# A change to a kernel

A Trainium2 kernel in Tile for eight cores. Each change is traced through the code before it is run; then its result is given, and at the end why.

## The inputs

From the reference program:

~~~python
kernel_name = 'mk_seq_postln_d1_jaxref_r4_8566f2'
~~~

The reference program's inputs, by name, type and shape, before any split over the cores:

~~~text
L0_attn_q: bfloat16 [4, 2048, 256]
L0_attn_in_proj_weight: bfloat16 [768, 256]
L0_attn_in_proj_bias: bfloat16 [768]
L0_attn_out_w: bfloat16 [256, 256]
L0_attn_out_b: bfloat16 [256]
L0_attn_rel_pe: bfloat16 [129, 16]
L0_ffn_Wr: bfloat16 [8, 256]
L0_ffn_Wqkv: bfloat16 [8, 256, 384]
L0_ffn_Wo: bfloat16 [8, 128, 256]
~~~

## The kernel

This version passes the check below. Parts that the changes do not touch are left out, as marked.

~~~python
import numpy as np
import ml_dtypes
import concourse.bass as bass
import concourse.tile as tile
from concourse import mybir
from concourse.kernels.custom_comms.mesh import (
    tile_mesh_allgather_device,
    tile_mesh_alltoall_device,
)
F32 = mybir.dt.float32
F16 = mybir.dt.float16
BF = mybir.dt.bfloat16
ACTF = mybir.ActivationFunctionType
OP = mybir.AluOpType
AX = mybir.AxisListType
GROUPS = [list(range(8))]
NB = 4
L = 2048
E = 256
PITCH = 384
DELAY = 5
def input_shard_spec():
    w = ("core_a", "core_b", "hbm")
    return {"L0_ffn_Wqkv": (w, None, None), "L0_ffn_Wo": (w, None, None)}
def _dump(name, ap):
    pass
def _host_constants():
    bf = ml_dtypes.bfloat16
    c = {}
    c["identb"] = np.eye(128, dtype=np.float32).astype(bf)
    c["nidentb"] = (-np.eye(128, dtype=np.float32)).astype(bf)
    c["identf"] = np.eye(128, dtype=np.float32)
    c["ident64"] = np.concatenate([np.eye(64)] * 2, 0).astype(np.float16)
    c["trib"] = np.triu(np.ones((128, 128), np.float32), 1).astype(bf)
    place = np.zeros((32, 2, 128), np.float32)
    psel = np.zeros((128, 64), np.float16)
    dmask = np.zeros((32, 2), np.float32)
    col = np.zeros((128, 2), np.float32)
    for r in range(32):
        for t in range(2):
# ... lines 41 to 51 left out
    c["iota256"] = np.tile(np.arange(256, dtype=np.float32), (128, 1)).astype(bf)
# ... lines 53 to 55 left out
    c["rope"] = np.concatenate([np.cos(ang), np.sin(ang)], -1).astype(np.float32).astype(bf)
    i = np.arange(128)
    c["causal"] = np.where(i[:, None] >= i[None], 0.0, -1e30).astype(np.float32)
    c["eye8"] = np.eye(8, dtype=np.float32)
    c["iota15"] = np.tile(np.arange(1, 16, dtype=np.float32), (128, 1))
    return c
PACKS = {
    "a32": (F32, ("identf", "cols", "place", "dmask")),
    "a16": (BF, ("identb", "nidentb", "psel", "ident64")),
    "b32": (F32, ("causal", "iota15")),
    "b16": (BF, ("trib", "iota256", "rope")),
}
class K:
    def __init__(self, tc, ins, out):
        self.tc, self.nc, self.ins, self.out = tc, tc.nc, ins, out
        self.cready = set()
    def setup(self):
        tc, nc, ins = self.tc, self.nc, self.ins
        cp = self.cp
        cc = _host_constants()
        self.pid = nc.sync.partition_id()
        pid = self.pid
        self.const = {}
        def load(pack, eng):
# ... lines 80 to 89 left out
            t = cp.tile(list(whole.shape), dt, name="c_" + pack)
# ... lines 91 to 95 left out
        self.xt0 = self.load_x(0)
        load("a16", nc.scalar)
        load("a32", nc.scalar)
        con = self.const
        self.identb, self.nidentb = con["identb"], con["nidentb"]
        self.psel, self.ident64 = con["psel"].bitcast(F16), con["ident64"].bitcast(F16)
        self.identf, self.cols = con["identf"], con["cols"]
        self.pgen = self.preps()
        for _ in range(5):
            next(self.pgen)
        place = con["place"][0:32, :].rearrange("p (a c) -> p a c", a=2)
        dmask = con["dmask"][0:32, :]
        wrow = self.sp.tile([32, 3, E], BF, name="wrow")
        ip = ins["L0_attn_in_proj_weight"].rearrange("(s r) e -> r s e", s=3)
        nc.sync.dma_start(out=wrow[:], in_=ip[bass.ds(pid * 32, 32), :, :])
        rel = self.sp.tile([128, 16], BF, name="rel")
        nc.scalar.dma_start(out=rel[:], in_=ins["L0_attn_rel_pe"][1:129, :])
        r0b = self.sp.tile([128, 16], BF, name="r0b")
        nc.scalar.dma_start(out=r0b[:], in_=ins["L0_attn_rel_pe"][0:1, :].broadcast_to([128, 16]))
        brow = self.sp.tile([32, 3], BF, name="brow")
# ... lines 116 to 118 left out
        brow2 = self.sp.tile([1, 3, 32], BF, name="brow2")
# ... lines 120 to 122 left out
        ones1 = self.sp.tile([1, 128], F32, name="ones1")
        nc.vector.memset(ones1[:], 1.0)
        self.W = cp.tile([128, 2, 96], BF, name="W")
        pv = self.psm("pv", BF)
# ... lines 127 to 132 left out
        drep = self.sp.tile([128, 2, 64], F32, name="drep")
# ... lines 134 to 142 left out
        th = self.sp.tile([128, 128], F16, name="th")
        self.T = cp.tile([128, 128], F16, name="T")
        nc.vector.tensor_scalar(out=th[:], in0=pt[:, 0:128], scalar1=maskk, scalar2=None, op0=OP.mult)
        nc.vector.tensor_tensor(out=self.T[:], in0=pt[:, 0:128], in1=th[:], op=OP.subtract)
        delta = self.sp.tile([32, 1], F32, name="delta")
        nc.vector.tensor_copy(out=delta[:], in_=pt[0:32, 127:128])
        dm = self.sp.tile([32, 4, 32], F32, name="dm")
        nc.vector.memset(dm[:], 0.0)
        nc.vector.tensor_scalar(out=dm[:, :, 0:2], in0=dmask.unsqueeze(1).broadcast_to([32, 4, 2]), scalar1=delta[:], scalar2=None, op0=OP.mult)
        wf = self.sp.tile([32, E], F32, name="wf")
        nc.vector.tensor_copy(out=wf[:], in_=wrow[:, 0, :])
        bfl = self.sp.tile([32, 3], F32, name="bfl")
# ... lines 155 to 158 left out
        self.WC = cp.tile([128, 2, 2, 32], BF, name="WC")
# ... lines 160 to 163 left out
        r0rep = self.sp.tile([1, 2, 64], F32, name="r0rep")
# ... lines 165 to 175 left out
        bq2 = self.sp.tile([1, 2, 32], F32, name="bq2")
# ... lines 177 to 179 left out
        self.bias = cp.tile([128, 3], F32, name="bias")
        nc.vector.tensor_copy(out=self.bias[:], in_=pb[:, 0:3])
        self.bqv = cp.tile([128, 64], F32, name="bqv")
        nc.vector.tensor_copy(out=self.bqv[:], in_=pb[:, 64:128])
        self.band = nc.dram_tensor("band", [4 * L * PITCH], F16)
        self.qk = nc.dram_tensor("qk", [2 * 64 * L], F16)
        self.aux = nc.dram_tensor("aux", [128 * 1024], F16)
        self.rr = [cp.tile([128, 2, 4, 384], F16, name=f"rr{h}") for h in range(2)]
        for t in self.rr:
            nc.gpsimd.memset(t[:, :, :, 0:128], 0.0)
        self.mexp = [cp.tile([128, 16, 32], BF, name=f"mexp{i}") for i in range(2)]
        for t in self.mexp:
            nc.gpsimd.memset(t[:], 0.0)
        self.KTb = [cp.tile([128, L], F16, name=f"KT{i}") for i in range(2)]
        self.QTb = [cp.tile([128, L], F16, name=f"QT{i}") for i in range(2)]
# ... lines 195 to 198 left out
        self.VT = [cp.tile([128, 16, 2, 33], F16, name=f"VT{i}") for i in range(2)]
# ... lines 200 to 203 left out
    def setup2(self):
        nc, ins, cp, load = self.nc, self.ins, self.cp, self.load
        pid = self.pid
        load("b32", nc.sync)
        load("b16", nc.sync)
        con = self.const
        self.trib, self.iota, self.causal, self.iota15 = con["trib"], con["iota256"], con["causal"], con["iota15"]
        self.rope = con["rope"].rearrange("p (t c) -> p t c", t=16)
        e8 = nc.inline_tensor(self.cc["eye8"], name="cst_eye8")
        self.emask = cp.tile([128, 8], F32, name="emask")
        nc.sync.dma_start(out=self.emask[:], in_=e8[bass.ds(pid, 1), :].broadcast_to([128, 8]))
        self.iotap = cp.tile([128, 2], F32, name="iotap")
        nc.vector.tensor_copy(out=self.iotap[:, 0:1], in_=self.cols[:, 1:2])
        nc.vector.tensor_scalar(out=self.iotap[:, 1:2], in0=self.cols[:, 1:2], scalar1=128.0, scalar2=None, op0=OP.add)
        self.onesb = cp.tile([128, 128], BF, name="onesb")
        nc.vector.memset(self.onesb[:], 1.0)
        self.nhalf = cp.tile([128, 1], F32, name="nhalf")
        nc.vector.memset(self.nhalf[:], -0.5)
        ow = self.sp.tile([128, 2, E], BF, name="ow")
# ... lines 223 to 227 left out
        self.OW = cp.tile([128, 2, E], F16, name="OW")
        nc.vector.tensor_copy(out=self.OW[:], in_=pt[:, 0:512].rearrange("p (j c) -> p j c", j=2))
        obr = cp.tile([1, E], BF, name="obr")
        nc.sync.dma_start(out=obr[:], in_=ins["L0_attn_out_b"][:].unsqueeze(0))
        self.obr = obr
        wr = self.sp.tile([8, E], BF, name="wr")
        nc.sync.dma_start(out=wr[:], in_=ins["L0_ffn_Wr"][:, :])
        wrf = self.sp.tile([8, E], F32, name="wrf")
# ... lines 236 to 239 left out
        self.WR = cp.tile([128, 2, 8], F32, name="WR")
        nc.vector.tensor_copy(out=self.WR[:], in_=pr[:, 0:16].rearrange("p (j c) -> p j c", j=2))
        sq = self.sp.tile([128, 2, 8], F32, name="sq")
        nc.vector.tensor_tensor(out=sq[:], in0=self.WR[:], in1=self.WR[:], op=OP.mult)
        onesf = self.sp.tile([128, 128], F32, name="onesf")
# ... lines 245 to 248 left out
        n8 = self.sp.tile([128, 8], F32, name="n8")
        nc.vector.tensor_tensor(out=n8[:], in0=pn[:, 0:8], in1=self.emask[:], op=OP.mult)
        n1 = self.sp.tile([128, 1], F32, name="n1")
        nc.vector.tensor_reduce(out=n1[:], in_=n8[:], op=OP.add, axis=AX.X)
        half = self.sp.tile([128, 1], F32, name="half")
        nc.vector.memset(half[:], 0.5)
        bnd = self.sp.tile([128, 1], F32, name="bnd")
        nc.gpsimd.tensor_tensor(out=bnd[:], in0=n1[:], in1=half[:], op=OP.pow)
        self.lo0 = cp.tile([128, 1], F32, name="lo0")
# ... lines 258 to 260 left out
        for k in range(6):
            s = cp.tile([128, 1], F32, name=f"step{k}")
            nc.vector.tensor_scalar(out=s[:], in0=self.lo0[:], scalar1=-2.0 / 16 ** (k + 1), scalar2=None, op0=OP.mult)
            iw = cp.tile([128, 15], F32, name=f"iw{k}")
# ... lines 265 to 267 left out
        self.th0 = cp.tile([128, 15], F32, name="th0")
        nc.vector.tensor_scalar(out=self.th0[:], in0=self.iw[0][:], scalar1=self.lo0[:], scalar2=None, op0=OP.add)
        self.wqkv = cp.tile([128, 2, 384], BF, name="wqkv")
        nc.sync.dma_start(out=self.wqkv[:], in_=ins["L0_ffn_Wqkv"][0].rearrange("(j p) c -> p j c", p=128))
        self.wo = cp.tile([128, E], BF, name="wo")
        nc.sync.dma_start(out=self.wo[:], in_=ins["L0_ffn_Wo"][0])
    def psm(self, name, dt=F32):
        return self.pm.tile([128, 512 if dt is F32 else 1024], dt, name=name, tag="misc")
    def preps(self):
        for b in range(NB):
            yield from self.prep(b)
    def load_x(self, b):
        xt = self.ap.tile([128, 16, E], BF, name="xtok", tag="xtok", bufs=1)
        for i in range(2):
            self.nc.sync.dma_start(out=xt[:, 8 * i : 8 * i + 8, :],
                                   in_=self.ins["L0_attn_q"][b, 1024 * i : 1024 * i + 1024].rearrange("(t p) e -> p t e", p=128))
        return xt
    def prep(self, b):
# ... lines 286 to 288 left out
        xT = ap.tile([128, 2, L], BF, name="xT", tag="xT", bufs=1)
# ... lines 290 to 299 left out
        KT, QT = self.KTb[b % 2], self.QTb[b % 2]
        self.KT[b], self.QT[b] = KT, QT
        HL = ap.tile([128, 2, 1024], F16, name="HL", tag="HL", bufs=1)
        H = HL[:, 0, :]
# ... lines 304 to 321 left out
        ext = self.wp.tile([128, 2], F16, name="ext", tag="ext")
        for i, op in enumerate((OP.max, OP.min)):
            e1 = self.wp.tile([128, 512], F16, name="e1", tag="e1", bufs=1)
# ... lines 325 to 327 left out
            e2 = self.wp.tile([128, 1], F32, name="e2", tag="e2")
# ... lines 329 to 334 left out
        ex2 = self.wp.tile([128, 2, 32], F32, name="ex2", tag="ex2")
        nc.vector.tensor_copy(out=ex2[:], in_=pe[:, 0:128].rearrange("p (a t c) -> p a t c", a=2, t=2)[:, :, 1, :])
        exb = self.wp.tile([128, 2, 32], F32, name="exb", tag="exb")
# ... lines 338 to 340 left out
        VT = self.VT[b % 2]
        mexp = self.mexp[b % 2]
        for i in range(2):
# ... lines 344 to 348 left out
            qv = self.wp.tile([128, 8, 64], F32, name="qv", tag="qv", bufs=1)
# ... lines 350 to 355 left out
            g1 = self.wp.tile([128, 8, 32], F32, name="g1", tag="g1", bufs=1)
            g2 = self.wp.tile([128, 8, 32], F32, name="g2", tag="g2", bufs=1)
# ... lines 358 to 360 left out
            gm = self.wp.tile([128, 8, 2], F32, name="gm", tag="gm")
# ... lines 362 to 373 left out
        A = ap.tile([128, 2, 512], F16, name="A", tag="A", bufs=1)
# ... lines 375 to 384 left out
        for m in range(4):
            C = self.C[b][m] = ap.tile([128, 2, 8, 320], F16, name="C", tag="C", bufs=4)
            for h in range(2):
                rr = self.rr[h]
                p = self.psm("prr")
                for t in range(4):
                    tt = 4 * m + t
                    nc.tensor.matmul(p[:, 128 * t : 128 * t + 128], QT[64 * h : 64 * h + 48, 128 * tt : 128 * tt + 128], self.T[64 * h : 64 * h + 48, :],
                                     start=(t == 0), stop=True, skip_group_check=True)
                pv = p[:].rearrange("p (t c) -> p t c", t=4)
                hi, lo = (rr[:, s, :, 128:256] for s in range(2))
                if b == 0:
                    nc.vector.tensor_copy(out=hi, in_=pv)
                    nc.vector.tensor_tensor(out=lo, in0=pv, in1=hi, op=OP.subtract)
                else:
                    r32 = self.wp.tile([128, 4, 128], F32, name="r32", tag="r32")
                    nc.scalar.copy(out=r32[:], in_=pv)
                    nc.gpsimd.tensor_copy(out=hi, in_=r32[:])
                    nc.gpsimd.tensor_tensor(out=lo, in0=r32[:], in1=hi, op=OP.subtract)
                    yield
                yield
                for s in range(2):
                    nc.vector.tensor_copy(out=rr[:, s, :, 256:384], in_=rr[:, s, :, 255:256].broadcast_to([128, 4, 128]))
                base = (4 * h + m) * 1024 * PITCH
                nc.sync.dma_start(out=bass.AP(band, base + w0, [[PITCH, 128], [128 * PITCH, 8], [1, 384 - w0]]),
                                  in_=rr[:, :, :, w0:384].rearrange("p s t c -> p (s t) c"))
                self.cready.add((b, m)) if h else None
                nc.sync.dma_start(out=C[64 * h : 64 * h + 64].rearrange("p s t c -> p (s t) c"),
                                  in_=bass.AP(band, base + 63, [[PITCH - 1, 64], [64 * PITCH, 16], [1, 320]]))
                yield
    def scores(self, b, m, k):
        nc = self.nc
        KT, QT, C = self.KT[b], self.QT[b], self.C[b]
        S = self.pst.tile([128, 2, 512], F32, name="S", tag="S")
# ... lines 419 to 425 left out
        for x, (sl, rows) in enumerate(mms):
# ... lines 427 to 437 left out
        P = self.pp.tile([128, 1024], F16, name="P", tag="P")
        nc.scalar.activation(out=P[:], in_=S[:].rearrange("p h q -> p (h q)"), func=ACTF.Exp)
        return P
    def values(self, b, m, k, P, first, last):
        nc = self.nc
        VT = self.VT[b % 2]
        if first:
            self.acc = [self.pa.tile([128, 512], F32, name=f"acc{r}", tag=f"acc{r}") for r in range(2)]
        for h in range(2):
            for qb in range(4):
                for r in range(2):
                    c0 = (qb * 2 + h) * 33
                    nc.tensor.matmul(self.acc[r][:, c0 : c0 + 33], P[64 * r : 64 * r + 64, 512 * h + 128 * qb : 512 * h + 128 * qb + 128],
                                     VT[64 * r : 64 * r + 64, k, h, :], start=(first and h == 0 and qb == 0), stop=True, skip_group_check=True)
        if not last:
            return
        if m % 2 == 0:
            self.osend[b, m // 2] = self.ap.tile([128, 8, 32], F32, name="osend", tag="osend")
        osend = self.osend[b, m // 2]
        t0 = self.wp.tile([128, 264], F32, name="t0", tag="t0")
        nc.vector.tensor_copy(out=t0[:], in_=self.acc[0][:, 0:264])
        t1 = self.wp.tile([128, 4, 2, 33], F32, name="t1", tag="t1")
        nc.vector.tensor_tensor(out=t1[:].rearrange("p a b c -> p (a b c)"), in0=self.acc[1][:, 0:264], in1=t0[:], op=OP.add)
        rl = self.wp.tile([128, 4, 2, 1], F32, name="rl", tag="rl")
        nc.vector.reciprocal(out=rl[:], in_=t1[:, :, :, 32:33])
        nc.vector.tensor_tensor(out=t1[:, :, :, 0:16], in0=t1[:, :, :, 0:16], in1=t1[:, :, :, 16:32], op=OP.add)
        so = 4 * (m % 2)
        nc.vector.tensor_tensor(out=osend[:, so : so + 4, :].rearrange("p a (h d) -> p a h d", h=2), in0=t1[:, :, :, 0:16],
                                in1=rl[:].broadcast_to([128, 4, 2, 16]), op=OP.mult)
    def main(self):
        pend = []
        for b in range(NB):
            n = 0
            for m in range(4):
                bandk = [k for k in range(16) if 4 * m - 1 <= k <= 4 * m + 4]
                order = [k for k in range(16) if k not in bandk] + bandk
                for i, k in enumerate(order):
                    P = self.scores(b, m, k)
                    done = None
                    if len(pend) == 2:
                        v = pend.pop(0)
                        self.values(*v)
                        if v[-1]:
                            done = v[:2]
                    pend.append((b, m, k, P, i == 0, i == 15))
                    yield b, n, done
                    n += 1
        for v in pend:
            self.values(*v)
    def layernorm(self, y, out):
        nc, wp = self.nc, self.wp
        st = wp.tile([128, 6], F32, name="bnst", tag="bnst")
        nc.vector.bn_stats(out=st[:], in_=y)
        mv = wp.tile([128, 2], F32, name="bnmv", tag="bnmv")
        nc.vector.bn_aggr(out=mv[:], in_=st[:])
        ve = wp.tile([128, 1], F32, name="bnve", tag="bnve")
        nc.vector.tensor_scalar(out=ve[:], in0=mv[:, 1:2], scalar1=1e-5, scalar2=None, op0=OP.add)
        rs = wp.tile([128, 1], F32, name="bnrs", tag="bnrs")
        nc.gpsimd.tensor_tensor(out=rs[:], in0=ve[:], in1=self.nhalf[:], op=OP.pow)
        nc.vector.tensor_scalar(out=out, in0=y, scalar1=mv[:, 0:1], scalar2=rs[:], op0=OP.subtract, op1=OP.mult)
    def post_x(self, b, a):
        nc, tc, fp, wp = self.nc, self.tc, self.fp, self.wp
        orecv = fp.tile([128, 8, 32], F32, name="orecv", tag="orecv")
        tile_mesh_alltoall_device(tc, orecv[:], self.osend[b, a][:], replica_groups=GROUPS)
        x0 = fp.tile([128, E], BF, name="x0", tag="x0")
        src = self.ins["L0_attn_q"][b].rearrange("(r p) e -> r p e", p=128)
        nc.sync.dma_start(out=x0[:], in_=src[bass.ds(self.pid + 8 * a, 1)].rearrange("o p e -> (o p) e"))
        for _ in range(DELAY):
            yield
        p = self.psm("po")
        for j in range(2):
            nc.tensor.transpose(p[:, 128 * j : 128 * j + 128], orecv[:, 4 * j : 4 * j + 4, :].rearrange("p r c -> p (r c)"), self.identf)
        oh = wp.tile([128, 256], F16, name="oh", tag="oh")
        ol = wp.tile([128, 256], F16, name="ol", tag="ol")
        nc.vector.tensor_copy(out=oh[:], in_=p[:, 0:256])
        nc.vector.tensor_tensor(out=ol[:], in0=p[:, 0:256], in1=oh[:], op=OP.subtract)
        yield
        p = self.psm("pj")
        for i, o in enumerate((oh, ol)):
            for j in range(2):
                nc.tensor.matmul(p[:, 0:256], o[:, 128 * j : 128 * j + 128], self.OW[:, j, :], start=(i == 0 and j == 0), stop=False)
        nc.tensor.matmul(p[:, 0:256], self.onesb[0:1, :], self.obr[:], start=False, stop=True)
        y = wp.tile([128, E], F32, name="y", tag="y")
        nc.vector.tensor_tensor(out=y[:], in0=p[:, 0:256], in1=x0[:], op=OP.add)
        x = fp.tile([128, E], F32, name="xown", tag="xown", bufs=4)
        self.layernorm(y[:], x[:])
        self.xown[b, a] = x
        yield
        p = self.psm("pxt")
        for j in range(2):
            nc.tensor.transpose(p[:, 128 * j : 128 * j + 128], x[:, 128 * j : 128 * j + 128], self.identf)
        xf = wp.tile([128, 256], F32, name="xf", tag="xf")
        nc.vector.tensor_copy(out=xf[:], in_=p[:, 0:256])
        snd = fp.tile([128, 136], F32, name="xsend", tag="xsend")
        nc.vector.tensor_copy(out=snd[:, 0:128].bitcast(BF), in_=x[:])
        yield
        p = self.psm("plg")
        for j in range(2):
            nc.tensor.matmul(p[:, 0:8], xf[:, 128 * j : 128 * j + 128], self.WR[:, j, :], start=(j == 0), stop=(j == 1))
        nc.vector.tensor_copy(out=snd[:, 128:136], in_=p[:, 0:8])
        xall = fp.tile([128, 8, 136], F32, name="xall", tag="xall")
        tile_mesh_allgather_device(tc, xall[:], snd[:], "R p f -> S p R f", replica_groups=GROUPS)
        self.xall[b, a] = xall
        for _ in range(DELAY if a else 1):
            yield
    def post_f(self, b):
        nc, tc, fp, wp = self.nc, self.tc, self.fp, self.wp
        xall = [self.xall[b, a] for a in range(2)]
        last = b == NB - 1
        lg = wp.tile([128, 16, 8], F32, name="lg", tag="lg")
        for a in range(2):
            nc.vector.tensor_tensor(out=lg[:, 8 * a : 8 * a + 8, :], in0=xall[a][:, :, 128:136],
                                    in1=self.emask[:].unsqueeze(1).broadcast_to([128, 8, 8]), op=OP.mult)
        v = wp.tile([128, 16], F32, name="v", tag="v")
        nc.vector.tensor_reduce(out=v[:], in_=lg[:], op=OP.add, axis=AX.X)
        lo, th = self.lo0, self.th0
        for k in range(6):
            ge = wp.tile([128, 15, 16], F32, name="ge", tag="ge")
            nc.vector.tensor_tensor(out=ge[:], in0=v[:].unsqueeze(1).broadcast_to([128, 15, 16]), in1=th[:].unsqueeze(2).broadcast_to([128, 15, 16]), op=OP.is_ge)
            ct = wp.tile([128, 15], BF, name="ct", tag="ct")
# ... lines 558 to 563 left out
            if k < 5:
                nxt = wp.tile([128, 15], F32, name="nxt", tag="nxt")
                nc.vector.tensor_scalar(out=nxt[:], in0=self.iw[k + 1][:], scalar1=lo[:], scalar2=None, op0=OP.add)
            ok = wp.tile([128, 15], F32, name="ok", tag="ok")
            n = wp.tile([128, 1], F32, name="nok", tag="nok")
            nc.vector.tensor_scalar(out=ok[:], in0=p[:, 0:15], scalar1=256.0, scalar2=0.0, op0=OP.is_ge, op1=OP.add, accum_out=n[:])
            if k < 5:
                th = wp.tile([128, 15], F32, name="thr", tag="thr")
                nc.vector.scalar_tensor_tensor(out=th[:], in0=n[:].broadcast_to([128, 15]), scalar=self.steps[k][:], in1=nxt[:], op0=OP.mult, op1=OP.add)
            lo2 = wp.tile([128, 1], F32, name="lo", tag="lo")
            nc.vector.scalar_tensor_tensor(out=lo2[:], in0=n[:], scalar=self.steps[k][:], in1=lo[:], op0=OP.mult, op1=OP.add)
            lo = lo2
        sel = wp.tile([128, 16], BF, name="sel", tag="sel")
        nc.vector.tensor_scalar(out=sel[:], in0=v[:], scalar1=lo[:], scalar2=None, op0=OP.is_ge)
        inc = wp.tile([128, 16], F32, name="inc", tag="inc")
        nc.vector.tensor_tensor_scan(out=inc[:], data0=self.onesf16[:], data1=sel[:], initial=0.0, op0=OP.mult, op1=OP.add)
        exc = wp.tile([128, 16], BF, name="exc", tag="exc")
# ... lines 581 to 583 left out
        nc.tensor.matmul(p[:, 0:16], self.trib, sel[:], start=True, stop=False)
        nc.tensor.matmul(p[:, 0:16], self.onesb[:], exc[:], start=False, stop=True)
        sl = wp.tile([128, 16], F32, name="sl", tag="sl")
        nc.vector.scalar_tensor_tensor(out=sl[:], in0=p[:, 0:16], scalar=1.0, in1=sel[:], op0=OP.add, op1=OP.mult)
        nc.vector.tensor_scalar(out=sl[:], in0=sl[:], scalar1=-1.0, scalar2=None, op0=OP.add)
        slb = fp.tile([128, 8, 2], BF, name="slb", tag="slb")
        nc.vector.tensor_copy(out=slb[:], in_=sl[:].rearrange("p (a r) -> p r a", a=2))
        slr = fp.tile([128, 8, 2], BF, name="slr", tag="slr")
        tile_mesh_alltoall_device(tc, slr[:], slb[:], replica_groups=GROUPS)
        yield
        rg = wp.tile([128, 16, 2], BF, name="rg", tag="rg")
        nc.vector.tensor_copy(out=rg[:, :, 0], in_=v[:])
        nc.vector.tensor_tensor(out=rg[:, :, 1], in0=v[:], in1=rg[:, :, 0], op=OP.subtract)
        Sel = fp.tile([128, 16, 256], BF, name="Sel", tag="big")
        for q in range(16):
            (nc.vector if last or q % 2 else nc.gpsimd).tensor_scalar(out=Sel[:, q, :], in0=self.iota, scalar1=sl[:, q : q + 1], scalar2=None, op0=OP.is_equal)
            if q % 4 == 3 and not last:
                yield
        if not last:
            for _ in range(4):
                yield
        p = self.psm("pxg")
        for q in range(16):
            for j in range(2):
                nc.tensor.matmul(p[:, 256 * j : 256 * j + 256], xall[q // 8][:, q % 8, 64 * j : 64 * j + 64].bitcast(BF), Sel[:, q, :],
                                 start=(q == 0 and j == 0), stop=(q == 15), skip_group_check=True)
            if q % 4 == 3 and q < 15 and not last:
                yield
        XgT = fp.tile([128, 2, 256], BF, name="XgT", tag="XgT")
        nc.vector.tensor_copy(out=XgT[:], in_=p[:].rearrange("p (j c) -> p j c", j=2))
        yield
        p = self.psm("prg")
        first = True
        for s in range(2):
            for q in range(16):
                nc.tensor.matmul(p[:, 128 * s : 128 * s + 64], Sel[:, q, 128 * s : 128 * s + 128], self.rope[:, q, :], start=first, stop=True, skip_group_check=True)
                first = False
                nc.tensor.matmul(p[:, 128 * s + 64 : 128 * s + 66], Sel[:, q, 128 * s : 128 * s + 128], rg[:, q, :], start=False, stop=True, skip_group_check=True)
        cs = wp.tile([128, 2, 66], F32, name="cs", tag="cs")
        nc.vector.tensor_copy(out=cs[:], in_=p[:, 0:256].rearrange("p (s c) -> p s c", s=2)[:, :, 0:66])
        yield
        ga = wp.tile([128, 2], F32, name="ga", tag="ga")
        nc.vector.tensor_tensor(out=ga[:], in0=cs[:, :, 64], in1=cs[:, :, 65], op=OP.add)
        nc.vector.tensor_scalar(out=ga[:], in0=ga[:], scalar1=-1.0, scalar2=80.0, op0=OP.mult, op1=OP.min)
        ge2 = wp.tile([128, 2], F32, name="ge2", tag="ge2")
        nc.scalar.activation(out=ge2[:], in_=ga[:], func=ACTF.Exp)
        nc.vector.tensor_scalar(out=ge2[:], in0=ge2[:], scalar1=1.0, scalar2=None, op0=OP.add)
        QK = fp.tile([128, 2, 2, 128], BF, name="QK", tag="QK")
        V = fp.tile([128, 2, 128], BF, name="V", tag="V")
        for s in range(2):
            p = self.psm("pqkv")
            for j in range(2):
                nc.tensor.matmul(p[:, 0:384], XgT[:, j, 128 * s : 128 * s + 128], self.wqkv[:, j, :], start=(j == 0), stop=(j == 1))
            qk = p[:, 0:256].rearrange("p (x d) -> p x d", x=2)
            tc1 = wp.tile([128, 2, 2, 32], F32, name="tc1", tag="tc1")
            ts1 = wp.tile([128, 2, 2, 32], F32, name="ts1", tag="ts1")
# ... lines 640 to 649 left out
        selT = fp.tile([128, 2, 2, 8, 128], BF, name="selT", tag="big")
        for a in range(2):
# ... lines 652 to 654 left out
            for s in range(2):
                nc.vector.tensor_scalar(out=selT[:, s, a, :, :], in0=p[:].rearrange("p (e t) -> p e t", e=8),
                                        scalar1=self.iotap[:, s : s + 1], scalar2=None, op0=OP.is_equal)
            yield
        p = self.psm("pqt", BF)
        for x in range(2):
            for s in range(2):
                nc.tensor.transpose(p[:, 256 * x + 128 * s : 256 * x + 128 * s + 128], QK[:, s, x, :], self.identb)
        QKT = fp.tile([128, 2, 256], BF, name="QKT", tag="QKT")
        nc.vector.tensor_copy(out=QKT[:], in_=p[:, 0:512].rearrange("p (x c) -> p x c", x=2))
        yield
        p = self.psm("psc")
        nc.tensor.matmul(p[:, 0:128], QKT[:, 0, 0:128], QKT[:, 1, 0:128], start=True, stop=True, skip_group_check=True)
        nc.tensor.matmul(p[:, 128:384], QKT[:, 0, 128:256], QKT[:, 1, :], start=False, stop=True, skip_group_check=True)
        sm = wp.tile([128, 384], F32, name="sm", tag="sm", bufs=1)
        nc.vector.tensor_tensor(out=sm[:, 0:128], in0=p[:, 0:128], in1=self.causal, op=OP.add)
        nc.vector.tensor_copy(out=sm[:, 128:256], in_=p[:, 128:256])
        nc.vector.tensor_tensor(out=sm[:, 256:384], in0=p[:, 256:384], in1=self.causal, op=OP.add)
        mx = wp.tile([128, 2], F32, name="mx", tag="mx")
# ... lines 674 to 678 left out
        pr = wp.tile([128, 384], F32, name="pr", tag="pr", bufs=1)
        rsum = wp.tile([128, 2], F32, name="rsum", tag="rsum")
# ... lines 681 to 684 left out
        pb = wp.tile([128, 384], BF, name="pb", tag="pb")
# ... lines 686 to 691 left out
        pT = wp.tile([128, 384], BF, name="pT", tag="pT")
# ... lines 693 to 697 left out
        avT = wp.tile([128, 256], BF, name="avT", tag="avT")
        nc.vector.tensor_copy(out=avT[:], in_=p[:, 0:256])
        yield
        p = self.psm("pxp")
        for s in range(2):
            nc.tensor.matmul(p[:, 256 * s : 256 * s + 256], avT[:, 128 * s : 128 * s + 128], self.wo[:], start=(s == 0), stop=True, skip_group_check=True)
        xp = fp.tile([128, 512], BF, name="xp", tag="xp")
        nc.vector.tensor_copy(out=xp[:], in_=p[:])
        xpa = fp.tile([128, 8, 512], BF, name="xpa", tag="big")
        tile_mesh_allgather_device(tc, xpa[:], xp[:], "R p f -> S p R f", replica_groups=GROUPS)
        yield
        for _ in range(DELAY):
            yield
        for a in range(2):
            p = self.psm("pfin")
            for e in range(8):
                for s in range(2):
                    if e == 4 and s == 0 and not last:
                        yield
                    nc.tensor.matmul(p[:, 0:256], selT[:, s, a, e, :], xpa[:, e, 256 * s : 256 * s + 256], start=(e == 0 and s == 0), stop=(e == 7 and s == 1))
            y = wp.tile([128, E], F32, name="y", tag="y")
            nc.vector.tensor_tensor(out=y[:], in0=p[:, 0:256], in1=self.xown[b, a][:], op=OP.add)
            fin = fp.tile([128, E], BF, name="fin", tag="fin")
            self.layernorm(y[:], fin[:])
            fall = fp.tile([128, 8, E], BF, name="fall", tag="fall", bufs=1)
            tile_mesh_allgather_device(tc, fall[:], fin[:], "R p f -> S p R f", replica_groups=GROUPS)
            nc.sync.dma_start(out=self.out[b, 1024 * a : 1024 * a + 1024].rearrange("(r p) e -> p r e", p=128), in_=fall[:])
            yield
def _drain(*gens):
    for g in gens:
        for _ in g:
            pass
def kernel(tc, ins, outs):
    nc = tc.nc
    k = K(tc, ins, outs[0])
    PS = bass.MemoryType.PSUM
    with tc.tile_pool(name="cp", bufs=1) as k.cp, tc.tile_pool(name="ap", bufs=2) as k.ap, tc.tile_pool(
        name="wp", bufs=2
    ) as k.wp, tc.tile_pool(name="pp", bufs=5) as k.pp, tc.tile_pool(
        name="pst", bufs=2, space=PS
    ) as k.pst, tc.tile_pool(name="pa", bufs=1, space=PS) as k.pa, tc.tile_pool(name="pm", bufs=2, space=PS) as k.pm:
        k.KT, k.QT, k.C, k.osend, k.xown, k.xall = {}, {}, {}, {}, {}, {}
        with tc.tile_pool(name="sp", bufs=1) as k.sp:
# ... lines 741 to 744 left out
            k.onesf16 = k.cp.tile([128, 16], F32, name="onesf16")
            nc.vector.memset(k.onesf16[:], 1.0)
        with tc.tile_pool(name="fp", bufs=2, reuse_waits="tile") as k.fp:
            posts = []
            engines = {mybir.EngineType.PE, mybir.EngineType.Activation, mybir.EngineType.DVE}
            with tc.manual_schedule(engines=engines):
                for b, n, done in k.main():
                    if done is not None and done[1] % 2 == 1:
                        posts.append(k.post_x(done[0], done[1] // 2))
                        if done[1] == 3:
                            posts.append(k.post_f(done[0]))
                    while posts and next(posts[0], posts) is posts:
                        posts.pop(0)
                    if n % 8 in (0, 2, 3, 5, 7):
                        next(k.pgen, None)
                _drain(*posts)
                _drain(k.post_x(NB - 1, 1), k.post_f(NB - 1))
~~~

## The check

Each version is built for the chip and then run in the instruction-level simulator with its race detector on. The run must end, and the outputs must be finite and agree with the reference within bounds. A version can fail by a data race, a semaphore race, a deadlock, NaN or inf, wrong values, a read of memory that it has not written, or a refusal by the build. The simulator fills memory that was never written with NaN and refuses most reads of bytes that still belong to an earlier tile. Tile gives a tile its slot at its first write; tiles of one tag take their slots in the order in which the code first writes them, while other ready work may be reordered; a deadlock over slots is found when the kernel is built. The race detector takes semaphore waits and drains, with what follows from them, as order. Queue order serves between TensorE's matmuls and transposes, except in the row-tile case below; on another engine it does not order a compute instruction's write after an earlier compute instruction's read, whatever the distance. It also counts as data races, when nothing orders them, two engines on one PSUM bank and 32-partition quadrant, reads included; two matmuls from different row tiles of one tiling mode into one bank and quadrant; and two Pool instructions in which different Q7 cores both read or both write the same 16 partitions, the cores being counted from each operand's start partition. A wait on an engine's compute instruction covers its earlier compute instructions. Most reads of SBUF or PSUM bytes last written under another tensor's name are refused, padding included.

## Change 1, to the kernel above

~~~diff
--- before.py
+++ after.py
@@ -31,6 +31,7 @@
     c["nidentb"] = (-np.eye(128, dtype=np.float32)).astype(bf)
     c["identf"] = np.eye(128, dtype=np.float32)
     c["ident64"] = np.concatenate([np.eye(64)] * 2, 0).astype(np.float16)
+    c["identh"] = np.eye(128).astype(np.float16)
     c["trib"] = np.triu(np.ones((128, 128), np.float32), 1).astype(bf)
     place = np.zeros((32, 2, 128), np.float32)
     psel = np.zeros((128, 64), np.float16)
@@ -61,7 +62,7 @@
     return c
 PACKS = {
     "a32": (F32, ("identf", "cols", "place", "dmask")),
-    "a16": (BF, ("identb", "nidentb", "psel", "ident64")),
+    "a16": (BF, ("identb", "nidentb", "psel", "ident64", "identh")),
     "b32": (F32, ("causal", "iota15")),
     "b16": (BF, ("trib", "iota256", "rope")),
 }
@@ -99,6 +100,7 @@
         con = self.const
         self.identb, self.nidentb = con["identb"], con["nidentb"]
         self.psel, self.ident64 = con["psel"].bitcast(F16), con["ident64"].bitcast(F16)
+        self.identh = con["identh"].bitcast(F16)
         self.identf, self.cols = con["identf"], con["cols"]
         self.pgen = self.preps()
         for _ in range(5):
@@ -393,15 +395,8 @@
                                      start=(t == 0), stop=True, skip_group_check=True)
                 pv = p[:].rearrange("p (t c) -> p t c", t=4)
                 hi, lo = (rr[:, s, :, 128:256] for s in range(2))
-                if b == 0:
-                    nc.vector.tensor_copy(out=hi, in_=pv)
-                    nc.vector.tensor_tensor(out=lo, in0=pv, in1=hi, op=OP.subtract)
-                else:
-                    r32 = self.wp.tile([128, 4, 128], F32, name="r32", tag="r32")
-                    nc.scalar.copy(out=r32[:], in_=pv)
-                    nc.gpsimd.tensor_copy(out=hi, in_=r32[:])
-                    nc.gpsimd.tensor_tensor(out=lo, in0=r32[:], in1=hi, op=OP.subtract)
-                    yield
+                (nc.scalar.copy if b else nc.vector.tensor_copy)(out=hi, in_=pv)
+                nc.vector.tensor_tensor(out=lo, in0=pv, in1=hi, op=OP.subtract)
                 yield
                 for s in range(2):
                     nc.vector.tensor_copy(out=rr[:, s, :, 256:384], in_=rr[:, s, :, 255:256].broadcast_to([128, 4, 128]))
@@ -451,9 +446,11 @@
                                      VT[64 * r : 64 * r + 64, k, h, :], start=(first and h == 0 and qb == 0), stop=True, skip_group_check=True)
         if not last:
             return
-        if m % 2 == 0:
-            self.osend[b, m // 2] = self.ap.tile([128, 8, 32], F32, name="osend", tag="osend")
-        osend = self.osend[b, m // 2]
+        split = b == NB - 1
+        if m == 0 or (split and m == 2):
+            nh = 1 if split else 2
+            self.osend[b, m // 2] = self.ap.tile([128, 8, nh, 32], F32, name="osend", tag="osend%d" % nh, bufs=1 if nh == 2 else 2)
+        osend = self.osend[b, m // 2 if split else 0][:, :, 0 if split else m // 2, :]
         t0 = self.wp.tile([128, 264], F32, name="t0", tag="t0")
         nc.vector.tensor_copy(out=t0[:], in_=self.acc[0][:, 0:264])
         t1 = self.wp.tile([128, 4, 2, 33], F32, name="t1", tag="t1")
@@ -484,61 +481,105 @@
                     n += 1
         for v in pend:
             self.values(*v)
-    def layernorm(self, y, out):
+    def ln_stats(self, y, n):
         nc, wp = self.nc, self.wp
-        st = wp.tile([128, 6], F32, name="bnst", tag="bnst")
-        nc.vector.bn_stats(out=st[:], in_=y)
-        mv = wp.tile([128, 2], F32, name="bnmv", tag="bnmv")
-        nc.vector.bn_aggr(out=mv[:], in_=st[:])
-        ve = wp.tile([128, 1], F32, name="bnve", tag="bnve")
-        nc.vector.tensor_scalar(out=ve[:], in0=mv[:, 1:2], scalar1=1e-5, scalar2=None, op0=OP.add)
-        rs = wp.tile([128, 1], F32, name="bnrs", tag="bnrs")
-        nc.gpsimd.tensor_tensor(out=rs[:], in0=ve[:], in1=self.nhalf[:], op=OP.pow)
-        nc.vector.tensor_scalar(out=out, in0=y, scalar1=mv[:, 0:1], scalar2=rs[:], op0=OP.subtract, op1=OP.mult)
-    def post_x(self, b, a):
+        mv = wp.tile([128, n, 2], F32, name="bnmv", tag="bnmv%d" % n)
+        for i in range(n):
+            st = wp.tile([128, 6], F32, name="bnst", tag="bnst")
+            nc.vector.bn_stats(out=st[:], in_=y[:, i, :])
+            nc.vector.bn_aggr(out=mv[:, i, :], in_=st[:])
+        ve = wp.tile([128, n], F32, name="bnve", tag="bnve%d" % n)
+        nc.vector.tensor_scalar(out=ve[:], in0=mv[:, :, 1], scalar1=1e-5, scalar2=None, op0=OP.add)
+        rs = wp.tile([128, n], F32, name="bnrs", tag="bnrs%d" % n)
+        nc.gpsimd.tensor_tensor(out=rs[:], in0=ve[:], in1=self.nhalf[:].broadcast_to([128, n]), op=OP.pow)
+        return mv, rs
+    def ln_apply(self, y, n, stats, out):
+        mv, rs = stats
+        for i in range(n):
+            self.nc.vector.tensor_scalar(out=out[:, i, :], in0=y[:, i, :], scalar1=mv[:, i, 0:1], scalar2=rs[:, i : i + 1], op0=OP.subtract, op1=OP.mult)
+    def post_x(self, b, halves):
         nc, tc, fp, wp = self.nc, self.tc, self.fp, self.wp
-        orecv = fp.tile([128, 8, 32], F32, name="orecv", tag="orecv")
-        tile_mesh_alltoall_device(tc, orecv[:], self.osend[b, a][:], replica_groups=GROUPS)
-        x0 = fp.tile([128, E], BF, name="x0", tag="x0")
-        src = self.ins["L0_attn_q"][b].rearrange("(r p) e -> r p e", p=128)
-        nc.sync.dma_start(out=x0[:], in_=src[bass.ds(self.pid + 8 * a, 1)].rearrange("o p e -> (o p) e"))
+        n = len(halves)
+        tail = b == NB - 1
+        t = str(n)
+        orecv = fp.tile([128, 8, n, 32], F32, name="orecv", tag="orecv" + t, bufs=1)
+        tile_mesh_alltoall_device(tc, orecv[:].rearrange("p r a c -> p r (a c)"), self.osend[b, halves[0]][:].rearrange("p r a c -> p r (a c)"),
+                                  replica_groups=GROUPS, stream="o")
+        x0 = fp.tile([128, n, E], BF, name="x0", tag="x0" + t, bufs=1)
+        src = self.ins["L0_attn_q"][b].rearrange("(a r p) e -> r p a e", p=128, r=8)
+        nc.sync.dma_start(out=x0[:], in_=src[bass.ds(self.pid, 1), :, halves[0] : halves[0] + n, :].rearrange("o p a e -> (o p) a e"))
         for _ in range(DELAY):
             yield
-        p = self.psm("po")
-        for j in range(2):
-            nc.tensor.transpose(p[:, 128 * j : 128 * j + 128], orecv[:, 4 * j : 4 * j + 4, :].rearrange("p r c -> p (r c)"), self.identf)
-        oh = wp.tile([128, 256], F16, name="oh", tag="oh")
-        ol = wp.tile([128, 256], F16, name="ol", tag="ol")
-        nc.vector.tensor_copy(out=oh[:], in_=p[:, 0:256])
-        nc.vector.tensor_tensor(out=ol[:], in0=p[:, 0:256], in1=oh[:], op=OP.subtract)
-        yield
+        oT = wp.tile([128, 2, n, 256], F16, name="oT", tag="oT" + t, bufs=1)
+        if tail:
+            p = self.psm("po")
+            for j in range(2):
+                nc.tensor.transpose(p[:, 128 * j : 128 * j + 128], orecv[:, 4 * j : 4 * j + 4, 0, :], self.identf)
+            nc.vector.tensor_copy(out=oT[:, 0, 0, :], in_=p[:, 0:256])
+            nc.vector.tensor_tensor(out=oT[:, 1, 0, :], in0=p[:, 0:256], in1=oT[:, 0, 0, :], op=OP.subtract)
+            yield
+        else:
+            ohl = wp.tile([128, 2, n, 8, 32], F16, name="ohl", tag="ohl", bufs=1)
+            for i in range(n):
+                nc.vector.tensor_copy(out=ohl[:, 0, i], in_=orecv[:, :, i, :])
+                nc.vector.tensor_tensor(out=ohl[:, 1, i], in0=orecv[:, :, i, :], in1=ohl[:, 0, i], op=OP.subtract)
+            yield
+            yield
+            p = self.psm("po", F16)
+            for k in range(2):
+                for i in range(n):
+                    for j in range(2):
+                        nc.tensor.transpose(p[:, 512 * k + 256 * i + 128 * j : 512 * k + 256 * i + 128 * j + 128], ohl[:, k, i, 4 * j : 4 * j + 4, :], self.identh)
+            nc.vector.tensor_copy(out=oT[:].rearrange("p k i c -> p (k i c)"), in_=p[:])
+            yield
+            yield
         p = self.psm("pj")
-        for i, o in enumerate((oh, ol)):
+        pf = p[:, 0 : 256 * n].rearrange("p (i c) -> p i c", i=n)
+        for i in range(n):
+            for k in range(2):
+                for j in range(2):
+                    nc.tensor.matmul(pf[:, i, :], oT[:, k, i, 128 * j : 128 * j + 128], self.OW[:, j, :], start=(i == 0 and k == 0 and j == 0), stop=False, skip_group_check=True)
+            nc.tensor.matmul(pf[:, i, :], self.onesb[0:1, :], self.obr[:], start=False, stop=True, skip_group_check=True)
+            if i == 0 and n == 2:
+                yield
+        y = wp.tile([128, n, E], F32, name="y", tag="y" + t, bufs=1)
+        nc.vector.tensor_tensor(out=y[:], in0=pf, in1=x0[:], op=OP.add)
+        st = self.ln_stats(y, n)
+        if not tail:
+            yield
+            yield
+        x = fp.tile([128, n, E], F32, name="xown", tag="xown" + t)
+        self.ln_apply(y, n, st, x)
+        for i in range(n):
+            self.xown[b, halves[i]] = x[:, i, :]
+        snd = fp.tile([128, n, 136], F32, name="xsend", tag="xsend" + t, bufs=1)
+        if tail:
+            yield
+        else:
+            nc.vector.tensor_copy(out=snd[:, :, 0:128].bitcast(BF), in_=x[:])
+            yield
+            yield
+        p = self.psm("pxt")
+        for i in range(n):
             for j in range(2):
-                nc.tensor.matmul(p[:, 0:256], o[:, 128 * j : 128 * j + 128], self.OW[:, j, :], start=(i == 0 and j == 0), stop=False)
-        nc.tensor.matmul(p[:, 0:256], self.onesb[0:1, :], self.obr[:], start=False, stop=True)
-        y = wp.tile([128, E], F32, name="y", tag="y")
-        nc.vector.tensor_tensor(out=y[:], in0=p[:, 0:256], in1=x0[:], op=OP.add)
-        x = fp.tile([128, E], F32, name="xown", tag="xown", bufs=4)
-        self.layernorm(y[:], x[:])
-        self.xown[b, a] = x
-        yield
-        p = self.psm("pxt")
-        for j in range(2):
-            nc.tensor.transpose(p[:, 128 * j : 128 * j + 128], x[:, 128 * j : 128 * j + 128], self.identf)
-        xf = wp.tile([128, 256], F32, name="xf", tag="xf")
-        nc.vector.tensor_copy(out=xf[:], in_=p[:, 0:256])
-        snd = fp.tile([128, 136], F32, name="xsend", tag="xsend")
-        nc.vector.tensor_copy(out=snd[:, 0:128].bitcast(BF), in_=x[:])
-        yield
+                nc.tensor.transpose(p[:, 256 * i + 128 * j : 256 * i + 128 * j + 128], x[:, i, 128 * j : 128 * j + 128], self.identf)
+        xf = wp.tile([128, n, 256], F32, name="xf", tag="xf" + t, bufs=1)
+        nc.vector.tensor_copy(out=xf[:].rearrange("p i c -> p (i c)"), in_=p[:, 0 : 256 * n])
+        if tail:
+            nc.vector.tensor_copy(out=snd[:, :, 0:128].bitcast(BF), in_=x[:])
+        yield
+        if not tail:
+            yield
         p = self.psm("plg")
-        for j in range(2):
-            nc.tensor.matmul(p[:, 0:8], xf[:, 128 * j : 128 * j + 128], self.WR[:, j, :], start=(j == 0), stop=(j == 1))
-        nc.vector.tensor_copy(out=snd[:, 128:136], in_=p[:, 0:8])
-        xall = fp.tile([128, 8, 136], F32, name="xall", tag="xall")
-        tile_mesh_allgather_device(tc, xall[:], snd[:], "R p f -> S p R f", replica_groups=GROUPS)
-        self.xall[b, a] = xall
-        for _ in range(DELAY if a else 1):
+        for i in range(n):
+            for j in range(2):
+                nc.tensor.matmul(p[:, 8 * i : 8 * i + 8], xf[:, i, 128 * j : 128 * j + 128], self.WR[:, j, :], start=(i == 0 and j == 0), stop=(j == 1), skip_group_check=True)
+        nc.vector.tensor_copy(out=snd[:, :, 128:136], in_=p[:, 0 : 8 * n].rearrange("p (i c) -> p i c", i=n))
+        xall = fp.tile([128, 8, n, 136], F32, name="xall", tag="xall" + t, bufs=3 - n)
+        tile_mesh_allgather_device(tc, xall[:].rearrange("p r a c -> p r (a c)"), snd[:].rearrange("p a c -> p (a c)"), "R p f -> S p R f", replica_groups=GROUPS, stream="x")
+        for i in range(n):
+            self.xall[b, halves[i]] = xall[:, :, i, :]
+        for _ in range(DELAY):
             yield
     def post_f(self, b):
         nc, tc, fp, wp = self.nc, self.tc, self.fp, self.wp
@@ -589,18 +630,15 @@
         slb = fp.tile([128, 8, 2], BF, name="slb", tag="slb")
         nc.vector.tensor_copy(out=slb[:], in_=sl[:].rearrange("p (a r) -> p r a", a=2))
         slr = fp.tile([128, 8, 2], BF, name="slr", tag="slr")
-        tile_mesh_alltoall_device(tc, slr[:], slb[:], replica_groups=GROUPS)
+        tile_mesh_alltoall_device(tc, slr[:], slb[:], replica_groups=GROUPS, stream="s")
         yield
         rg = wp.tile([128, 16, 2], BF, name="rg", tag="rg")
         nc.vector.tensor_copy(out=rg[:, :, 0], in_=v[:])
         nc.vector.tensor_tensor(out=rg[:, :, 1], in0=v[:], in1=rg[:, :, 0], op=OP.subtract)
         Sel = fp.tile([128, 16, 256], BF, name="Sel", tag="big")
         for q in range(16):
-            (nc.vector if last or q % 2 else nc.gpsimd).tensor_scalar(out=Sel[:, q, :], in0=self.iota, scalar1=sl[:, q : q + 1], scalar2=None, op0=OP.is_equal)
+            nc.vector.tensor_scalar(out=Sel[:, q, :], in0=self.iota, scalar1=sl[:, q : q + 1], scalar2=None, op0=OP.is_equal)
             if q % 4 == 3 and not last:
-                yield
-        if not last:
-            for _ in range(4):
                 yield
         p = self.psm("pxg")
         for q in range(16):
@@ -704,24 +742,35 @@
         xp = fp.tile([128, 512], BF, name="xp", tag="xp")
         nc.vector.tensor_copy(out=xp[:], in_=p[:])
         xpa = fp.tile([128, 8, 512], BF, name="xpa", tag="big")
-        tile_mesh_allgather_device(tc, xpa[:], xp[:], "R p f -> S p R f", replica_groups=GROUPS)
+        tile_mesh_allgather_device(tc, xpa[:], xp[:], "R p f -> S p R f", replica_groups=GROUPS, stream="p")
         yield
         for _ in range(DELAY):
             yield
-        for a in range(2):
+        groups = ((0,), (1,)) if last else ((0, 1),)
+        for grp in groups:
+            n = len(grp)
             p = self.psm("pfin")
-            for e in range(8):
-                for s in range(2):
-                    if e == 4 and s == 0 and not last:
+            pf = p[:, 0 : 256 * n].rearrange("p (i c) -> p i c", i=n)
+            for i, a in enumerate(grp):
+                for e in range(8):
+                    for s in range(2):
+                        nc.tensor.matmul(pf[:, i, :], selT[:, s, a, e, :], xpa[:, e, 256 * s : 256 * s + 256], start=(i == 0 and e == 0 and s == 0),
+                                         stop=(e == 7 and s == 1), skip_group_check=True)
+                    if e % 2 == 1 and not last:
                         yield
-                    nc.tensor.matmul(p[:, 0:256], selT[:, s, a, e, :], xpa[:, e, 256 * s : 256 * s + 256], start=(e == 0 and s == 0), stop=(e == 7 and s == 1))
-            y = wp.tile([128, E], F32, name="y", tag="y")
-            nc.vector.tensor_tensor(out=y[:], in0=p[:, 0:256], in1=self.xown[b, a][:], op=OP.add)
-            fin = fp.tile([128, E], BF, name="fin", tag="fin")
-            self.layernorm(y[:], fin[:])
-            fall = fp.tile([128, 8, E], BF, name="fall", tag="fall", bufs=1)
-            tile_mesh_allgather_device(tc, fall[:], fin[:], "R p f -> S p R f", replica_groups=GROUPS)
-            nc.sync.dma_start(out=self.out[b, 1024 * a : 1024 * a + 1024].rearrange("(r p) e -> p r e", p=128), in_=fall[:])
+            y = wp.tile([128, n, E], F32, name="y", tag="y%d" % n, bufs=1)
+            for i, a in enumerate(grp):
+                nc.vector.tensor_tensor(out=y[:, i, :], in0=pf[:, i, :], in1=self.xown[b, a], op=OP.add)
+            st = self.ln_stats(y, n)
+            if not last:
+                yield
+                yield
+            fin = fp.tile([128, n, E], BF, name="fin", tag="fin%d" % n, bufs=1)
+            self.ln_apply(y, n, st, fin)
+            fall = fp.tile([128, 8, n, E], BF, name="fall", tag="fall%d" % n, bufs=3 - n)
+            tile_mesh_allgather_device(tc, fall[:].rearrange("p r a c -> p r (a c)"), fin[:].rearrange("p a c -> p (a c)"), "R p f -> S p R f", replica_groups=GROUPS, stream="f")
+            for i, a in enumerate(grp):
+                nc.sync.dma_start(out=self.out[b, 1024 * a : 1024 * a + 1024].rearrange("(r p) e -> p r e", p=128), in_=fall[:, :, i, :])
             yield
 def _drain(*gens):
     for g in gens:
@@ -749,13 +798,14 @@
             engines = {mybir.EngineType.PE, mybir.EngineType.Activation, mybir.EngineType.DVE}
             with tc.manual_schedule(engines=engines):
                 for b, n, done in k.main():
-                    if done is not None and done[1] % 2 == 1:
-                        posts.append(k.post_x(done[0], done[1] // 2))
-                        if done[1] == 3:
-                            posts.append(k.post_f(done[0]))
+                    if done == (NB - 1, 1):
+                        posts.append(k.post_x(NB - 1, (0,)))
+                    elif done is not None and done[1] == 3:
+                        posts.append(k.post_x(done[0], (0, 1)))
+                        posts.append(k.post_f(done[0]))
                     while posts and next(posts[0], posts) is posts:
                         posts.pop(0)
                     if n % 8 in (0, 2, 3, 5, 7):
                         next(k.pgen, None)
                 _drain(*posts)
-                _drain(k.post_x(NB - 1, 1), k.post_f(NB - 1))
+                _drain(k.post_x(NB - 1, (1,)), k.post_f(NB - 1))
~~~

### Trace

1. The diff, hunk by hunk.
   - `identh` (fp16 128x128) joins pack `a16`, and `self.identh` is its bitcast.
   - `prep`: `r32` and its Pool copies go, as does one `yield` for b > 0. `hi` comes from ScalarE and `lo` from VectorE.
   - `values`: `osend` becomes tag `osend2` (bufs 1) or `osend1` (bufs 2).
   - `layernorm` splits into `ln_stats` and `ln_apply`.
   - `post_x` takes a tuple of halves. Tags `orecv`, `x0`, `oT`, `y`, `xown`, `xsend`, `xf` and `xall` get suffix 1 or 2, and `ohl` is new.
   - The collectives gain `stream=`.
   - `Sel` goes wholly to VectorE, and four yields go.
   - `pfin` covers both halves in one bank. `fin` and `fall` get suffixes.
   - The main loop starts `post_x` once per batch, and the last batch gets a second one after the loop.

2. `hi`/`lo`. For b > 0, `nc.scalar.copy` writes `hi` from `pv`, then VectorE reads `pv` and `hi`. Could ScalarE and VectorE meet on one PSUM bank? The VectorE instruction reads `hi`, which the ScalarE copy writes, so the generated wait separates them. It has one PSUM operand and one SBUF operand, which is legal. Both accesses stay separate.

3. `po`, not tail. `psm("po", F16)` takes the `else` size, 1024 elements of 2 bytes, or 2048 bytes, one bank. The columns 512k + 256i + 128j run 0, 128, 256 and so on to 896, and the last transpose ends at 1024. Every element is written before `in_=p[:]`. Input and output are both fp16, as the Trainium skill's PSUM page requires of a transpose (input dtype, uncast). The flattening `p k i c` matches `oT[:, k, i, 128*j...]`. Nothing is read unwritten.

4. `pj`, `plg` and `pfin` with n = 2. Does the second half lose its sum? `start` is true only for i = 0's first matmul. The skill's PSUM page says this clears the whole bank's bits, so columns 256..511 (or 8..15 in `plg`) are overwritten first and then accumulate. No second `start` clears the first group. The arithmetic stands.

5. `x0`. `(a r p) e -> r p a e` gives token a·1024 + r·128 + p. The earlier index `pid + 8*a` in blocks of 128 gives the same token. For `osend`, batch 0 m = 0 creates the tile, m = 1 fills ranks 4..7 of half 0, and m = 2 and 3 fill half 1. For batch 3, m = 0 and m = 2 create separate tiles. All bytes are written before the all-to-all.

6. Batch order. `done` for (b, 3) appears at n = 1 of the next batch, since `pend` holds two. Batch 3's m = 3 is handled after the loop, so `(1,)` is posted once. `osend2` has one slot: batch 1's first write is at n = 17, when m = 0 ends, while batch 0's all-to-all is issued near n = 1. The slot is requested after its reader. Some yield counts lie in left-out lines, so the exact drift of `prep` and of the posts cannot be fixed.

7. Space is a question, because most tags are now doubled. Growth in bytes per partition:
   - `identh` +256
   - `osend` +2048
   - `orecv` +1024
   - `x0` +512
   - `oh`/`ol` (2048) to `oT2` 2048 + `oT1` 1024 + `ohl` 2048: +3072
   - `y` +1024
   - `xown` 4096 to 4096 + 2048: +2048
   - `xsend` +544
   - `xall` 8704 to 8704 + 2·4352: +8704
   - `xf` +1024
   - `fin` +512
   - `fall` 4096 to 8192 + 2·4096: +12288
   - `r32` −4096

   The sum is about 28,960, which is not small, so the total is needed.

8. Printed tiles after the change, a lower bound.
   - `cp`: packs at least 1552 + 1024 + 572 + 2816. `rr` is 12288, `KT`/`QT` 16384, `VT` 4224, `mexp` 2048. `wqkv` 1536, `OW` 1024, `wo` 512, `obr` 512. The small ones (`W`, `T`, `WC`, `bqv`, `onesb`, `iw` and others) are about 2040. About 46,530.
   - `ap`: `xtok` 8192, `xT` 8192, `HL` 4096, `A` 2048. `C` is 4·10240 = 40960, `osend2` 2048, `osend1` 2048. Together 67,584.
   - `pp`: 5·2048 = 10,240.
   - `wp`: `qv` 2048, `e1`/`g1`/`g2` 3072, `ex2`/`exb` 1024, `t0`/`t1` 4224. `oT`/`ohl` 5120, `y` 3072, `xf` 3072, `lg` 1024, `ge` 1920. `cs` 1056, `tc1`/`ts1` 2048, `sm`/`pr` 3072, `pb`/`pT` 3072, `avT` 1024. The small ones are about 1450. About 36,300.
   - `fp`: `orecv` 3072, `x0` 1536, `xown` 6144, `xsend` 1632, `xall` 17408, `slb`/`slr` 128. `big` 16384, `XgT` 2048, `QK` 2048, `V` 1024, `QKT` 2048, `xp` 2048, `fin` 1536, `fall` 16384. Together 73,440.

   The total is about 234,090 bytes.

9. Against the limit. The skill's SBUF page gives 224 KiB per partition (229,376) and about 208 KiB (212,992) usable after the descriptor scratch. The total passes even the first figure, before the left-out tiles and padding.
   Could pools share space? `sp` closes before `fp` opens and is not counted. `cp`, `ap`, `wp`, `pp` and `fp` are all open together in `kernel`. Without `offset=`, tags with different names do not share slots, so here `fall1` cannot lie in `fall2`.
   As a cross-check, the version before is 234,090 − 28,960, about 205,130. That lies under 212,992, in keeping with its having passed. The excess over usable space is about 21 KB.

10. Remaining places, briefly. `rs` with `nhalf` broadcast to [128, n] is an SBUF-only Pool operation and legal. The tail's unmerged `orecv[:, 4*j : 4*j + 4, 0, :]` is contiguous at n = 1. Whether the collectives accept `stream=` is not shown, so nothing rests on it.

11. Weighing. The dataflow, bank use and indices close. The space sum does not, and it would be met at build time on every schedule, before any ordering question. The forecast is that the build refuses the kernel for lack of SBUF.

Verdict before the run: the build refuses it (chance of passing: 10 in 100).

### Result

The version was refused by the build.

~~~text
ValueError: Not enough space for pool "fp" with 71.71875 kb per partition, max_allocated=0 in MemoryType.SB. There was 49.84375 kb per partition left
Pool allocated at kernel.py:850
~~~

## Trying a fix

Steps 7 to 9 found this. Step 8's `fp` sum, 73,440 bytes, is exactly the message's 71.71875 kb; 49.84375 kb (51,040 bytes) was left, so 22,400 bytes are missing. The suffixed tags reserve merged and single slots together. Batches must share those slots, and sequential tiles must need fewer.

~~~diff
--- before.py
+++ after.py
@@ -503,13 +503,13 @@
         tail = b == NB - 1
         t = str(n)
-        orecv = fp.tile([128, 8, n, 32], F32, name="orecv", tag="orecv" + t, bufs=1)
+        orecv = fp.tile([128, 8, n, 32], F32, name="orecv", tag="orecv", bufs=1)
         tile_mesh_alltoall_device(tc, orecv[:].rearrange("p r a c -> p r (a c)"), self.osend[b, halves[0]][:].rearrange("p r a c -> p r (a c)"),
                                   replica_groups=GROUPS, stream="o")
-        x0 = fp.tile([128, n, E], BF, name="x0", tag="x0" + t, bufs=1)
+        x0 = fp.tile([128, n, E], BF, name="x0", tag="x0", bufs=1)
         src = self.ins["L0_attn_q"][b].rearrange("(a r p) e -> r p a e", p=128, r=8)
         nc.sync.dma_start(out=x0[:], in_=src[bass.ds(self.pid, 1), :, halves[0] : halves[0] + n, :].rearrange("o p a e -> (o p) a e"))
         for _ in range(DELAY):
             yield
-        oT = wp.tile([128, 2, n, 256], F16, name="oT", tag="oT" + t, bufs=1)
+        oT = wp.tile([128, 2, n, 256], F16, name="oT", tag="oT", bufs=1)
         if tail:
             p = self.psm("po")
@@ -543,5 +543,5 @@
             if i == 0 and n == 2:
                 yield
-        y = wp.tile([128, n, E], F32, name="y", tag="y" + t, bufs=1)
+        y = wp.tile([128, n, E], F32, name="y", tag="y", bufs=1)
         nc.vector.tensor_tensor(out=y[:], in0=pf, in1=x0[:], op=OP.add)
         st = self.ln_stats(y, n)
@@ -549,9 +549,9 @@
             yield
             yield
-        x = fp.tile([128, n, E], F32, name="xown", tag="xown" + t)
+        x = fp.tile([128, n, E], F32, name="xown", tag="xown")
         self.ln_apply(y, n, st, x)
         for i in range(n):
             self.xown[b, halves[i]] = x[:, i, :]
-        snd = fp.tile([128, n, 136], F32, name="xsend", tag="xsend" + t, bufs=1)
+        snd = fp.tile([128, n, 136], F32, name="xsend", tag="xsend", bufs=1)
         if tail:
             yield
@@ -564,5 +564,5 @@
             for j in range(2):
                 nc.tensor.transpose(p[:, 256 * i + 128 * j : 256 * i + 128 * j + 128], x[:, i, 128 * j : 128 * j + 128], self.identf)
-        xf = wp.tile([128, n, 256], F32, name="xf", tag="xf" + t, bufs=1)
+        xf = wp.tile([128, n, 256], F32, name="xf", tag="xf", bufs=1)
         nc.vector.tensor_copy(out=xf[:].rearrange("p i c -> p (i c)"), in_=p[:, 0 : 256 * n])
         if tail:
@@ -648,5 +648,5 @@
             if q % 4 == 3 and q < 15 and not last:
                 yield
-        XgT = fp.tile([128, 2, 256], BF, name="XgT", tag="XgT")
+        XgT = fp.tile([128, 2, 256], BF, name="XgT", tag="XgT", bufs=1)
         nc.vector.tensor_copy(out=XgT[:], in_=p[:].rearrange("p (j c) -> p j c", j=2))
         yield
@@ -667,6 +667,6 @@
         nc.scalar.activation(out=ge2[:], in_=ga[:], func=ACTF.Exp)
         nc.vector.tensor_scalar(out=ge2[:], in0=ge2[:], scalar1=1.0, scalar2=None, op0=OP.add)
-        QK = fp.tile([128, 2, 2, 128], BF, name="QK", tag="QK")
-        V = fp.tile([128, 2, 128], BF, name="V", tag="V")
+        QK = fp.tile([128, 2, 2, 128], BF, name="QK", tag="QK", bufs=1)
+        V = fp.tile([128, 2, 128], BF, name="V", tag="V", bufs=1)
         for s in range(2):
             p = self.psm("pqkv")
@@ -699,5 +699,5 @@
             for s in range(2):
                 nc.tensor.transpose(p[:, 256 * x + 128 * s : 256 * x + 128 * s + 128], QK[:, s, x, :], self.identb)
-        QKT = fp.tile([128, 2, 256], BF, name="QKT", tag="QKT")
+        QKT = fp.tile([128, 2, 256], BF, name="QKT", tag="QKT", bufs=1)
         nc.vector.tensor_copy(out=QKT[:], in_=p[:, 0:512].rearrange("p (x c) -> p x c", x=2))
         yield
@@ -759,5 +759,5 @@
                     if e % 2 == 1 and not last:
                         yield
-            y = wp.tile([128, n, E], F32, name="y", tag="y%d" % n, bufs=1)
+            y = wp.tile([128, n, E], F32, name="y", tag="y", bufs=1)
             for i, a in enumerate(grp):
                 nc.vector.tensor_tensor(out=y[:, i, :], in0=pf[:, i, :], in1=self.xown[b, a], op=OP.add)
@@ -766,7 +766,7 @@
                 yield
                 yield
-            fin = fp.tile([128, n, E], BF, name="fin", tag="fin%d" % n, bufs=1)
+            fin = fp.tile([128, n, E], BF, name="fin", tag="fin", bufs=1)
             self.ln_apply(y, n, st, fin)
-            fall = fp.tile([128, 8, n, E], BF, name="fall", tag="fall%d" % n, bufs=3 - n)
+            fall = fp.tile([128, 8, n, E], BF, name="fall", tag="big" if n == 2 else "fall", bufs=n)
             tile_mesh_allgather_device(tc, fall[:].rearrange("p r a c -> p r (a c)"), fin[:].rearrange("p a c -> p (a c)"), "R p f -> S p R f", replica_groups=GROUPS, stream="f")
             for i, a in enumerate(grp):
~~~

Pool `fp` falls by 20,512 bytes to 52,928; sharing `oT`, `y` and `xf` in `wp` raises the space left to 54,112, a margin of 1,184. Posts run one after another, and `selT` is finished before the merged `fall` takes a `big` slot, so no slot cycle appears. The `yield` removed from `prep` may bring a batch's preparation too early, and `stream=` is untried; either could show a hidden fault. Chance of passing: 66 in 100.

The patched version passed the check.

The run confirms that the build now fits `fp` and that outputs, waits and `stream=` pass; it was not run on a chip. The patch cures the fault, giving up the second slot of `fall` in the last batch and of `XgT`, `QK`, `V` and `QKT`. No hunk was tested alone. "Batches must share those slots" goes too far: `xall1` and `xall2` stay apart at 17,408 bytes. One shared tag would save nothing there, because the last batch keeps two `xall` tiles for `post_f`, and two slots of the merged size take the same 17,408 bytes.

## Why change 1 failed

The pools `cp`, `ap`, `wp`, `pp` and `fp` are open together, so `fp` must fit into what the others leave; the message and the nesting in `kernel` show this. Before the change each of these `fp` tiles had one tag for all batches, and `fp` summed to 47,808 bytes, so nothing was reserved twice.

On a chip. The build refuses this version, so no program exists and nothing reaches a chip.

The trace in hindsight. The forecast was right, and steps 7 to 9 decided it. Step 7's growth recounts to 28,960. Its "most tags are now doubled" overstates, since most of the kernel's tags keep one name, and its list omits the split `bnmv`, `bnve` and `bnrs` tags. Step 9's "about 21 KB" excess is a lower bound. The `cp` and `wp` totals carry rounded sums for small tiles, and one pack width is partly left out, so only the `fp` figure is confirmed exactly. The pass also answers two open points for this check: the yield drift of step 6 and the removed `yield` in `prep` did no harm there, and the collectives accept `stream=`, which the patched version keeps.

To carry over. When a change splits one tile's tag by size or group, add each new tag's bytes times its `bufs` to its pool, and compare the sum with what the other pools open at the same time leave.
